# A change to a kernel

A Trainium2 kernel in raw Bass. Each change is traced through the code before it is run; then its result is given, and at the end why.

## The inputs

From the reference program:

~~~python
kernel_name = 'mk_adj_resnorm_d2_adj_r2_0e04cb'
~~~

The reference program's inputs, by name, type and shape:

~~~text
x: float32 [64, 128, 256]
adj: int32 [64, 128, 128]
L0_gnn_Wq: float32 [256, 256]
L0_gnn_Wk: float32 [256, 256]
L0_gnn_Wv: float32 [256, 256]
L0_gnn_Wo: float32 [256, 256]
L1_gnn_attn_w: float32 [3, 512]
L1_gnn_attn_b: float32 [3]
L1_gnn_W1: float32 [3, 256, 1024]
L1_gnn_b1: float32 [3, 1024]
L1_gnn_W2: float32 [3, 1024, 256]
L1_gnn_b2: float32 [3, 256]
L1_gnn_g1: float32 [3, 256]
L1_gnn_beta1: float32 [3, 256]
L1_gnn_g2: float32 [3, 256]
L1_gnn_beta2: float32 [3, 256]
~~~

## The kernel

This version passes the check below. Parts that the changes do not touch are left out, as marked.

~~~python
from contextlib import ExitStack
import concourse.bass as bass
from concourse import mybir
F32 = mybir.dt.float32
F32R = mybir.dt.float32r
I32 = mybir.dt.int32
ALU = mybir.AluOpType
ACT = mybir.ActivationFunctionType
P = 128
GROUP = 4
EPS = 1e-5
MASKED = -1e30
FFB = [0, 1, 2, 0, 1, 2, 0, 1]
START = 1
LOWEST = -3.0e38
def split_product(pe, out, w, x, w_of, x_of, ks=(0, 1)):
    terms = [(a, b, k) for k in ks for a, b in ((0, 0), (0, 1), (1, 0))]
    for n, (a, b, k) in enumerate(terms):
        last = pe.matmul(out, w_of(w[a], k), x_of(x[b], k), start=(n == 0 and k == 0),
                         stop=(n == len(terms) - 1 and k == 1))
    return last
def gnn_kernel(nc, x_in, adj, Wq, Wk, Wv, Wo, attn_w, attn_b, W1, b1, W2, b2, g1, beta1, g2, beta2, out):
    B, N, D = x_in.shape
    L, F = b1.shape
    NH = 8
    DK = D // NH
    KT = D // P
    FT = F // P
    NG = B // GROUP
    TOK = GROUP * N
    T = L * NG
    SCALE = 1.0 / float(DK) ** 0.5
    assert N == P and KT == 2 and TOK == 512 and FT == 8 and NG % 2 == 0
    hist = nc.dram_tensor("hist", [T + NG, GROUP, N, D], F32).ap()
    mask_hist = nc.dram_tensor("mask_hist", [NG, GROUP, N, N], F32).ap()
# ... lines 36 to 42 left out
    def block_of(dram, t):
        return dram[bass.ds(t, 1)].rearrange("o j p d -> p (o j) d")
    with ExitStack() as whole:
        def tensor_maker(ctx, stage=""):
            return lambda name, shape, dt=F32: ctx.enter_context(nc.sbuf_tensor(stage + name, shape, dt))
        def sem_maker(ctx):
            return lambda *names: [ctx.enter_context(nc.semaphore(n)) for n in names]
        sb, sems = tensor_maker(whole), sem_maker(whole)
        ps = whole.enter_context(nc.psum_tensor("ps", [P, 8, 512], F32))
# ... lines 52 to 65 left out
        XW = D + 2
# ... lines 67 to 73 left out
        mv_out, ln_chain, ln_out = sems("mv_out", "ln_chain", "ln_out")
        ident_set, const_ld, w_ld, aff_set = sems("ident_set", "const_ld", "w_ld", "aff_set")
        stored = sems("stored_even", "stored_odd")
        def load_w1(e, layer):
            e.dma_start(w1_raw[:], W1[bass.ds(layer, 1)].rearrange("o (k p) f -> p (o k) f", p=P)).then_inc(w_ld, 16)
        def load_w2(e, layer):
            e.dma_start(w2_raw[:], W2[bass.ds(layer, 1)].rearrange("o (m p) d -> p (o m) d", p=P)).then_inc(w_ld, 16)
        def load_step(e, t, par, half):
# ... lines 82 to 86 left out
            e.dma_start(ab[par][:], attn_b[bass.ds(l, 1)].rearrange("(a o) -> a o", o=1).to_broadcast([P, 1])).then_inc(m_ld[par], 16)
            e.dma_start(gmask[par][:], block_of(mask_hist, t & (NG - 1))).then_inc(m_ld[par], 16)
        fence_dve = sb("fence_dve", [P, 192])
        holds = {"dve": 0, "pool": 0}
        fence_pool = sb("fence_pool", [P, 192])
        def hold_dve(e, sem, value):
            e.wait_ge(sem, value)
            n = holds["dve"] = holds["dve"] + 1
            e.memset(fence_dve[:, n:n + 1], 0.0)
        def hold_pool(e, sem, value):
            e.wait_ge(sem, value)
            n = holds["pool"] = holds["pool"] + 1
            e.tensor_tensor(fence_pool[:, n:n + 1], half_neg[:, 0:1], half_neg[:, 0:1], ALU.add)
        def layernorm_on_pool(e, chain, n0, stats, inv, y, dest, done=None):
            e.tensor_tensor(inv[:, 0, :], stats[:, :, 1], eps[:], ALU.add).then_inc(chain, 1)
            e.tensor_scalar(inv[:, 1, :], stats[:, :, 0], -1.0, None, ALU.mult).then_inc(chain, 1)
            e.wait_ge(chain, n0 + 1)
            e.tensor_tensor(inv[:, 2, :], inv[:, 0, :], half_neg[:], ALU.pow).then_inc(chain, 1)
            e.wait_ge(chain, n0 + 3)
            e.tensor_tensor(inv[:, 3, :], inv[:, 1, :], inv[:, 2, :], ALU.mult).then_inc(chain, 1)
            hold_pool(e, chain, n0 + 4)
            for j in range(GROUP):
                last = e.tensor_scalar(dest[:, j, :], y[:, j, 0:D], inv[:, 2, j:j + 1], inv[:, 3, j:j + 1],
                                       ALU.mult, ALU.add)
            last.then_inc(chain if done is None else done, 1)
        def ln_group(e, t, par):
            e.wait_ge(mv_out, t + 1)
            layernorm_on_pool(e, ln_chain, 4 * t, mv[par], inv, y[par], xo[par], ln_out)
            e.wait_ge(ln_out, START + t + 1)
        with ExitStack() as ctx:
            sb = tensor_maker(ctx, "att_")
            w_raw = sb("w_raw", [P, 4, KT, D])
            w_hi = sb("w_hi", [P, 4, KT, D], F32R)
            w_lo = sb("w_lo", [P, 4, KT, D], F32R)
# ... lines 121 to 129 left out
            v = [sb(f"v{i}", [P, GROUP, D]) for i in range(2)]
            probs = [sb(f"probs{i}", [P, NH, N]) for i in range(2)]
            probsT = sb("probsT", [P, NH, N])
            peak = [sb(f"peak{i}", [P, NH]) for i in range(2)]
            neg_peak = [sb(f"neg_peak{i}", [P, NH]) for i in range(2)]
            den = [sb(f"den{i}", [P, NH]) for i in range(2)]
            rden = sb("rden", [P, NH])
            rden_cols = sb("rden_cols", [P, NH, DK])
            rdenT = sb("rdenT", [P, KT, N])
            att = sb("att", [P, KT, N])
            attT = [sb("attT_hi", [P, KT, N], F32R), sb("attT_lo", [P, KT, N], F32R)]
            stats = sb("a_stats", [P, GROUP, 6])
            wa_ld = sems("wqk_ld", "wvo_ld")
            wa_split, xq_ld = sems("wa_split", "xq_ld")
            x_ld = sems("x_ld_even", "x_ld_odd")
            (masks_made, xT_made, xT_hi_out, xT_lo_out, proj_made, proj_out, s_made, scored, peaked, exped,
             pT_made, pT_out_b, pT_out_a, pv_made, den_inv, rden_out, rdenT_made, rdenT_out, att_out,
             attT_hi_out, attT_lo_out, wo_made, y_out, bn_out, eye_made, eye_added) = sems(
                "masks_made", "xT_made", "xT_hi_out", "xT_lo_out", "proj_made", "proj_out", "s_made", "scored",
                "peaked", "exped", "pT_made", "pT_out_b", "pT_out_a", "pv_made", "den_inv", "rden_out",
                "rdenT_made", "rdenT_out", "att_out", "attT_hi_out", "attT_lo_out", "wo_made", "y_out", "bn_out",
                "eye_made", "eye_added")
            S = ps[:, 0:4, 0:2 * N]
            A = [ps[:, 4, :], ps[:, 5, :]]
            PB = [ps[:, 6, :], ps[:, 7, :]]
            def steps(e, body, first=0):
                with e.Fori(first, NG // 2 - 1) as q:
                    for par in range(2):
                        body(q, par, True, True)
                body(NG // 2 - 1, 0, True, False)
                body(NG // 2 - 1, 1, False, False)
            def graphs(q, par, a1):
                t = 2 * q + par
                for j in range(GROUP):
                    if j + 2 < GROUP:
                        yield j, GROUP * t + j, True, (True, t, par, j + 2)
                    else:
                        yield j, GROUP * t + j, a1 or j + 1 < GROUP, (a1, t + 1, 1 - par, j + 2 - GROUP)
            block = ctx.enter_context(nc.Block())
            @block.sync
            def _(e):
                def load(t, par):
                    e.dma_start(xl[par][:], block_of(x_g, t)).then_inc(x_ld[par], 16)
                    e.dma_start(adjl[par][:], block_of(adj_g, t)).then_inc(x_ld[par], 16)
                for sem in stored + mask1_st:
                    e.sem_inc(sem, START)
                e.dma_start(xq[:], block_of(x_g, 0)).then_inc(xq_ld, 16)
                for n, w in ((0, Wq), (1, Wk)):
                    e.dma_start(w_raw[:, n], w.rearrange("(k p) n -> p k n", p=P)).then_inc(wa_ld[0], 16)
                load(0, 0)
                load(1, 1)
                e.wait_ge(xT_made, 2)
                e.dma_start(xq[:], block_of(x_g, 1)).then_inc(xq_ld, 16)
                load_w1(e, 0)
                load_w2(e, 0)
                def body(q, par, more):
                    t = 2 * q + par
                    if more:
                        e.wait_ge(xT_made, 2 * (t + 2))
                        e.dma_start(xq[:], block_of(x_g, t + 2)).then_inc(xq_ld, 16)
                    e.wait_ge(masks_made, 2 * (t + 1))
                    e.dma_start(block_of(mask_hist, t), mask1[par][:]).then_inc(mask1_st[par], 16)
                    if more:
                        e.wait_ge(y_out, START + GROUP * (t + 1))
                        load(t + 2, par)
                    if not isinstance(t, int) or t < NG - 1:
                        e.wait_ge(ln_out, START + t + 1)
                        e.dma_start(block_of(hist, t), xo[par][:]).then_inc(stored[par], 16)
                with e.Fori(0, NG // 2 - 1) as q:
                    for par in range(2):
                        body(q, par, True)
                for t in range(2):
                    e.wait_ge(mask1_st[t], START + 16)
                    load_step(e, t, t, 0)
                body(NG // 2 - 1, 0, False)
                body(NG // 2 - 1, 1, False)
                for par in range(2):
                    e.wait_ge(mask1_st[par], START + 16 * (NG // 2))
            @block.gpsimd
            def _(e):
                e.memset(ident[:], 0.0).then_inc(eye_made, 1)
                e.wait_ge(eye_made, 1)
                e.affine_select(out=ident[:], in_=ident[:], compare_op=ALU.not_equal, fill=1.0, base=0,
                                pattern=[[-1, P]], channel_multiplier=1).then_inc(ident_set, 1)
                e.memset(eps[:], EPS)
                e.memset(half_neg[:], -0.5).then_inc(eye_made, 1)
                e.sem_inc(ln_out, START)
                e.wait_ge(eye_made, 2)
                e.wait_ge(ident_set, 1)
                def make_masks(q1, par, t1):
                    hold_pool(e, x_ld[par], 32 * (q1 + 1))
                    e.tensor_scalar(mask[par][:], adjl[par][:], 0.0, MASKED, ALU.is_equal, ALU.mult).then_inc(masks_made, 1)
                    e.tensor_scalar(adj_f[:], adjl[par][:], 1.0, None, ALU.mult).then_inc(eye_added, 1)
                    e.wait_ge(eye_added, 2 * t1 + 1)
                    for j in range(GROUP):
                        ins = e.tensor_tensor(eye_sum[:, j, :], adj_f[:, j, :], ident[:], ALU.add)
                    ins.then_inc(eye_added, 1)
                    hold_pool(e, eye_added, 2 * t1 + 2)
                    hold_pool(e, mask1_st[par], START + 16 * q1)
                    e.tensor_scalar(mask1[par][:], eye_sum[:], 0.0, MASKED, ALU.is_le, ALU.mult).then_inc(masks_made, 1)
                make_masks(0, 0, 0)
                e.wait_ge(const_ld, 16 * (5 + 3 * L))
                e.tensor_tensor(affine[:, :, 2, :], affine[:, :, 1, :], b2_rows[:], ALU.add).then_inc(aff_set, 1)
                def body(q, par, a1, a2):
                    t = 2 * q + par
                    if a1:
                        e.wait_ge(masks_made, 2 * (t + 1))
                        e.wait_ge(peaked, GROUP * t + 1)
                        make_masks(q + (par + 1) // 2, 1 - par, t + 1)
                    if isinstance(t, int) and t == NG - 1:
                        return
                    e.wait_ge(stored[par], START + 16 * q)
                    ln_group(e, t, par)
                steps(e, body)
            @block.tensor
            def _(e):
                e.wait_ge(ident_set, 1)
                def transpose_x(t1, k):
                    if k == 0:
                        e.wait_ge(xq_ld, 16 * (t1 + 1))
                    if not isinstance(t1, int) or t1:
                        e.wait_ge(proj_out, 6 * t1 - 1 + k)
                    for j in range(GROUP):
                        mm = e.transpose(A[k][:, j * N:(j + 1) * N], xq[:, j, k * P:(k + 1) * P], ident[:])
                    mm.then_inc(xT_made, 1)
                def project(t1, par, n, parts=(0, 1)):
                    bank = A[n % 2]
                    if n == 0 and 0 in parts:
                        e.wait_ge(xT_hi_out, 2 * (t1 + 1))
                        e.wait_ge(xT_lo_out, 2 * (t1 + 1))
                    if n >= 2 and 0 in parts:
                        e.wait_ge(proj_out, 6 * t1 + n - 1)
                    if n < 4:
                        mm = split_product(e, bank, (w_hi, w_lo), xT,
# ... lines 264 to 271 left out
                    if 1 in parts:
                        mm.then_inc(proj_made, 1)
                def scores(i, par, j):
                    for h in range(NH):
                        r, c = h % 4, h // 4
                        rows = slice(DK * r, DK * (r + 1))
                        mm = e.matmul(S[:, r, c * N:(c + 1) * N], qk[par][rows, 2 * c, j * N:(j + 1) * N],
                                      qk[par][rows, 2 * c + 1, j * N:(j + 1) * N], start=True, stop=True)
                    mm.then_inc(s_made, 1)
                def fill(t, par, j, half, a1, a2, parts=(0, 1)):
                    if j < 3 and a1:
                        project(t + 1, 1 - par, 2 * j + half, parts)
                    if j == 3 and half == 0 and a2:
                        for k in parts:
                            transpose_x(t + 2, k)
                def body(q, par, a1, a2):
                    t = 2 * q + par
                    for j, i, _, (has2, t2, par2, j2) in graphs(q, par, a1):
                        e.wait_ge(exped, 2 * i + 1)
                        e.wait_ge(rdenT_out, START + i)
                        for h in range(4, 8):
                            mm = e.transpose(PB[1][:, (h - 4) * N:(h - 3) * N], probs[j % 2][:, h, :], ident[:])
                        mm.then_inc(pT_made, 1)
                        fill(t, par, j, 0, a1, a2, parts=(0,))
                        e.wait_ge(exped, 2 * i + 2)
                        e.wait_ge(y_out, START + i)
                        for h in range(4):
                            mm = e.transpose(PB[0][:, h * N:(h + 1) * N], probs[j % 2][:, h, :], ident[:])
                        mm.then_inc(pT_made, 1)
                        fill(t, par, j, 0, a1, a2, parts=(1,))
                        e.wait_ge(pT_out_b, i + 1)
                        e.wait_ge(rden_out, i + 1)
                        for k in range(KT):
                            mm = e.transpose(PB[1][:, k * N:(k + 1) * N],
                                             rden_cols[:, 4 * k:4 * k + 4].rearrange("p h d -> p (h d)"), ident[:])
                        mm.then_inc(rdenT_made, 1)
                        e.wait_ge(pT_out_a, i + 1)
                        for h in range(NH):
                            rows = slice(DK * (h % 4), DK * (h % 4 + 1))
                            mm = e.matmul(PB[0][rows, h // 4 * N:(h // 4 + 1) * N], v[par][:, j, h * DK:(h + 1) * DK],
                                          probsT[:, h, :], start=True, stop=True)
                        mm.then_inc(pv_made, 1)
                        if has2:
                            e.wait_ge(scored, i + 2)
                            if j2 == 0:
                                e.wait_ge(proj_out, 6 * t2 + 4)
                            scores(i + 2, par2, j2)
                        fill(t, par, j, 1, a1, a2)
                        e.wait_ge(attT_hi_out, i + 1)
                        e.wait_ge(attT_lo_out, i + 1)
                        split_product(e, PB[0][:, 0:D], attT, (w_hi, w_lo), lambda x, k: x[:, k, :],
                                      lambda w, k: w[:, 3, k, :]).then_inc(wo_made, 1)
                for k in range(KT):
                    transpose_x(0, k)
                for n in range(6):
                    e.wait_ge(wa_split, 2 if n < 4 else 4)
                    project(0, 0, n)
                scores(0, 0, 0)
                for k in range(KT):
                    transpose_x(1, k)
                e.wait_ge(scored, 1)
                scores(1, 0, 1)
                steps(e, body)
            @block.scalar
            def _(e):
                e.sem_inc(rdenT_out, START)
                for n, w in ((2, Wv), (3, Wo)):
                    e.dma_start(w_raw[:, n], w.rearrange("(k p) n -> p k n", p=P)).then_inc(wa_ld[1], 16)
                def on_all(c):
                    return c.rearrange("(o l) d -> o l d", o=1).to_broadcast([P, L, D])
                def xT_hi(t1, k):
                    e.wait_ge(xT_made, 2 * t1 + k + 1)
                    e.copy(xT[0][:, k, :], A[k]).then_inc(xT_hi_out, 1)
                def proj_copy(t1, par, n):
                    e.wait_ge(proj_made, 6 * t1 + n + 1)
                    dest = qk[par][:, n, :] if n < 4 else v[par][:, 2 * (n - 4):2 * (n - 3), :].rearrange("p j d -> p (j d)")
                    e.copy(dest, A[n % 2]).then_inc(proj_out, 1)
                def exps(i, b, half):
                    for h in range(4 - 4 * half, 8 - 4 * half):
                        ins = e.activation(probs[b][:, h, :], probs[b][:, h, :], ACT.Exp, bias=neg_peak[b][:, h:h + 1],
                                           scale=SCALE, accum_out=den[b][:, h:h + 1])
                    ins.then_inc(exped, 1)
                def body(q, par, a1, a2):
                    t = 2 * q + par
                    for j, i, has1, _ in graphs(q, par, a1):
                        if j > 0 and a1:
                            proj_copy(t + 1, 1 - par, 2 * (j - 1))
                            proj_copy(t + 1, 1 - par, 2 * (j - 1) + 1)
                        e.wait_ge(pT_made, 2 * i + 1)
                        e.copy(probsT[:, 4:8, :].rearrange("p h n -> p (h n)"), PB[1]).then_inc(pT_out_b, 1)
                        if j == 3 and a2:
                            for k in range(KT):
                                xT_hi(t + 2, k)
                        if has1 and j < 3:
                            e.wait_ge(peaked, i + 2)
                            exps(i + 1, (j + 1) % 2, 0)
                        e.wait_ge(rdenT_made, i + 1)
                        e.copy(rdenT[:], PB[1][:, 0:D].rearrange("p (k n) -> p k n", k=KT)).then_inc(rdenT_out, 1)
                        if has1:
                            if j == 3:
                                e.wait_ge(peaked, i + 2)
                                exps(i + 1, (j + 1) % 2, 0)
                            exps(i + 1, (j + 1) % 2, 1)
                for k in range(KT):
                    xT_hi(0, k)
                for n, c in ((0, g1), (1, beta1), (3, g2), (4, beta2)):
                    e.dma_start(affine[:, :, n, :], on_all(c)).then_inc(const_ld, 16)
                e.dma_start(b2_rows[:], on_all(b2)).then_inc(const_ld, 16)
                with nc.allow_non_contiguous_dma(reason="columns of b1, once"):
                    for l in range(L):
                        e.dma_start(b1_cols[:, l, :], b1[l].rearrange("(m p) -> p m", p=P)).then_inc(const_ld, 16)
                        e.dma_start(g1_cols[:, l, :], g1[l].rearrange("(k p) -> p k", p=P)).then_inc(const_ld, 16)
                        e.dma_start(beta1_cols[:, l, :], beta1[l].rearrange("(k p) -> p k", p=P)).then_inc(const_ld, 16)
                for n in range(6):
                    proj_copy(0, 0, n)
                for k in range(KT):
                    xT_hi(1, k)
                e.wait_ge(peaked, 1)
                exps(0, 0, 0)
                exps(0, 0, 1)
                steps(e, body)
            @block.vector
            def _(e):
                e.sem_inc(y_out, START)
                def split_weights(n):
                    pair = slice(2 * n, 2 * n + 2)
                    e.wait_ge(wa_ld[n], 32)
                    e.tensor_copy(w_hi[:, pair], w_raw[:, pair]).then_inc(wa_split, 1)
                    e.wait_ge(wa_split, 2 * n + 1)
                    e.tensor_tensor(w_lo[:, pair], w_raw[:, pair], w_hi[:, pair].bitcast(F32), ALU.subtract).then_inc(wa_split, 1)
                def xT_lo(t1):
                    for k in range(KT):
                        e.wait_ge(xT_hi_out, 2 * t1 + k + 1)
                        e.tensor_tensor(xT[1][:, k, :], A[k], xT[0][:, k, :].bitcast(F32), ALU.subtract).then_inc(xT_lo_out, 1)
                def masked_scores(i, t_, par, j, between=None, at=NH):
                    if j == 0:
                        e.wait_ge(masks_made, 2 * t_ + 1)
                    hold_dve(e, s_made, i + 1)
                    for h in range(NH):
                        if h == at:
                            between()
                        r, c = h % 4, h // 4
                        ins = e.tensor_tensor_reduce(out=probs[j % 2][:, h, :], in0=S[:, r, c * N:(c + 1) * N],
                                                     in1=mask[par][:, j, :], scale=1.0, scalar=LOWEST,
                                                     op0=ALU.add, op1=ALU.max, accum_out=peak[j % 2][:, h:h + 1])
                    ins.then_inc(scored, 1)
                    if between and at == NH:
                        between()
                    e.wait_ge(scored, i + 1)
                    e.tensor_scalar(neg_peak[j % 2][:], peak[j % 2][:], -SCALE, None, ALU.mult).then_inc(peaked, 1)
                def statistics(i, par, j):
                    e.wait_ge(y_out, START + i + 1)
                    e.bn_stats(stats[:, j, :], y[par][:, j, :]).then_inc(bn_out, 1)
                    if j == GROUP - 1:
                        hold_dve(e, bn_out, i + 1)
                        for n in range(GROUP):
                            ins = e.bn_aggr(mv[par][:, n, :], stats[:, n, :])
                        ins.then_inc(mv_out, 1)
                def body(q, par, a1, a2, before=True):
                    t = 2 * q + par
                    for j, i, _, (has2, t2, par2, j2) in graphs(q, par, a1):
                        e.wait_ge(exped, 2 * i + 2)
                        e.reciprocal(rden[:], den[j % 2][:]).then_inc(den_inv, 1)
                        e.wait_ge(den_inv, i + 1)
                        e.tensor_copy(rden_cols[:], rden[:].rearrange("p (h o) -> p h o", o=1)
                                      .to_broadcast([P, NH, DK])).then_inc(rden_out, 1)
                        e.wait_ge(pT_made, 2 * i + 2)
                        e.tensor_copy(probsT[:, 0:4, :].rearrange("p h n -> p (h n)"), PB[0]).then_inc(pT_out_a, 1)
                        if j == 0 and before:
                            statistics(i - 1, 1 - par, GROUP - 1)
                        if j == 3 and a2:
                            xT_lo(t + 2)
                        e.wait_ge(rdenT_out, START + i + 1)
                        e.wait_ge(pv_made, i + 1)
                        e.scalar_tensor_tensor(out=att[:].rearrange("p k n -> p (k n)"), in0=PB[0][:, 0:D], scalar=0.0,
                                               in1=rdenT[:].rearrange("p k n -> p (k n)"), op0=ALU.max, op1=ALU.mult).then_inc(att_out, 1)
                        e.wait_ge(att_out, i + 1)
                        e.tensor_copy(attT[0][:], att[:]).then_inc(attT_hi_out, 1)
                        e.wait_ge(attT_hi_out, i + 1)
                        e.tensor_tensor(attT[1][:], att[:], attT[0][:].bitcast(F32), ALU.subtract).then_inc(attT_lo_out, 1)
                        if j == 0 and before:
                            e.wait_ge(ln_out, START + t - 1)
                        if j == 0:
                            e.wait_ge(x_ld[par], 32 * (q + 1))
                        def residual(i=i, j=j):
                            e.wait_ge(wo_made, i + 1)
                            e.tensor_tensor(y[par][:, j, :], PB[0][:, 0:D], xl[par][:, j, :], ALU.add).then_inc(y_out, 1)
                        if has2:
                            masked_scores(i + 2, t2, par2, j2, residual, at=4 if j == GROUP - 1 else NH)
                        else:
                            residual()
                        if j < GROUP - 1:
                            statistics(i, par, j)
                split_weights(0)
                xT_lo(0)
                split_weights(1)
# ... lines 468 to 470 left out
                body(0, 0, True, True, before=False)
                body(0, 1, True, True)
                steps(e, body, first=1)
                statistics(B - 1, 1, GROUP - 1)
        with ExitStack() as ctx:
            sb = tensor_maker(ctx, "gnn_")
            W = [sb("w1_hi", [P, KT, F], F32R), sb("w1_lo", [P, KT, F], F32R)]
            V = [sb("w2_hi", [P, FT, D], F32R), sb("w2_lo", [P, FT, D], F32R)]
# ... lines 479 to 519 left out
            AGG = [ps[:, 5, :], ps[:, 6, :]]
            TB = ps[:, 7, :]
            shift, z = [TB[:, GROUP * i:GROUP * (i + 1)] for i in range(2)]
            e2 = TB
            HT = [TB, AGG[0]]
            FIRST = (L - 1) * NG
            def steps(e, body, new_layer=lambda l: None, peel_layer_end=False, peel_last_layer=False):
                pairs = NG // 2
                with e.Fori(0, L - 1) as l:
                    new_layer(l)
                    with e.Fori(0, pairs - peel_layer_end) as p:
                        for par in range(2):
                            body(l * pairs + p, par, 3, False, 0)
                    if peel_layer_end:
                        for par in range(2):
                            body(l * pairs + (pairs - 1), par, 3, par == 1, 0)
                new_layer(L - 1)
                first = (L - 1) * pairs
                if peel_last_layer:
                    for par in range(2):
                        body(first, par, 3, False, 1 + par)
                with e.Fori(first + peel_last_layer, L * pairs - 2) as q:
                    for par in range(2):
                        body(q, par, 3, False, 3 if peel_last_layer else 0)
                for t in range(T - 4, T):
                    body(t // 2, t % 2, T - 1 - t, False, 3)
            def ahead(q, par, d):
                return 2 * q + (par + d), (par + d) % 2, q + (par + d) // 2
            block = ctx.enter_context(nc.Block())
            @block.sync
            def _(e):
                def load_fin(t, par):
                    e.dma_start(fin[par][:], block_of(hist, t - FIRST)).then_inc(fin_ld[par], 16)
                def load_ahead(q, par):
                    _, _, h1 = ahead(q, par, 1)
                    t3, p3, h3 = ahead(q, par, 3)
                    e.wait_ge(y1_out, GROUP * (2 * q + par + 2))
                    load_step(e, t3, p3, h3)
                def store_x(q, par):
                    t = 2 * q + par
                    e.wait_ge(x_out, t + 1)
                    e.dma_start(block_of(hist, t + NG), xo[par][:]).then_inc(stored[par], 16)
                def store_out(q, par):
                    t = 2 * q + par
                    n = t - FIRST
                    half = q - FIRST // 2
                    e.wait_ge(fin_out, START + n + 1)
                    e.dma_start(block_of(out_g, n), fin[par][:]).then_inc(out_stored[par], 16)
                    if not isinstance(q, int) or t + 2 < T:
                        e.wait_ge(out_stored[par], 16 * (half + 1))
                        load_fin(t + 2, par)
                e.wait_ge(ln_out, START + NG)
                e.dma_start(block_of(hist, NG - 1), xo[1][:]).then_inc(stored[1], 16)
                for t in range(2):
                    e.dma_start(fin[t][:], block_of(hist, t)).then_inc(fin_ld[t], 16)
                e.wait_ge(y1_out, GROUP)
                load_step(e, 2, 0, 1)
                pairs = NG // 2
                def pair_of_steps(q):
                    load_ahead(q, 1)
                    store_x(q, 0)
                    load_ahead(q + 1, 0)
                    store_x(q, 1)
                load_ahead(0, 0)
                with e.Fori(0, L - 1) as l:
                    pair_of_steps(l * pairs)
                    e.wait_ge(w1_split, 2 * (l + 1))
                    load_w1(e, l + 1)
                    pair_of_steps(l * pairs + 1)
                    e.wait_ge(w2_split, 2 * (l + 1))
                    load_w2(e, l + 1)
                    with e.Fori(2, pairs) as p:
                        pair_of_steps(l * pairs + p)
                first = (L - 1) * pairs
                load_ahead(first, 1)
                with e.Fori(first + 1, L * pairs - 2) as q:
                    for par in range(2):
                        load_ahead(q, par)
                        store_out(q - 1, par)
                load_ahead(L * pairs - 2, 0)
                for t in range(T - 6, T):
                    store_out(t // 2, t % 2)
                for par in range(2):
                    e.wait_ge(stored[par], START + 16 * T // 2)
                    e.wait_ge(out_stored[par], 16 * NG // 2)
# ... lines 605 to 614 left out
                def row(l, n):
                    return affine[:, bass.ds(l, 1), n, :].rearrange("p o d -> p (o d)")
# ... lines 617 to 666 left out
                def body(q, par, more, layer_end, final):
                    if more >= 1:
                        t1, p1, _ = ahead(q, par, 1)
                        ln_attention(t1, p1)
                    if final >= 2:
                        t1, p1, _ = ahead(q, par, -1)
                        final_factors(t1, p1, final == 3)
                    if layer_end:
                        split_w2_lo(layer_of(2 * q + par + 1))
                    ln_ffn(2 * q + par, par, q, final >= 1)
                    if final >= 1:
                        final_sum(2 * q + par, par, q)
# ... lines 679 to 720 left out
                def body(q, par, more, layer_end, final):
                    t = 2 * q + par
                    t1, p1, _ = ahead(q, par, 1)
                    e.wait_ge(hT_hi_out, 2 * (t + 1))
                    e.wait_ge(hT_lo_out, 2 * (t + 1))
                    if more >= 1:
                        probs_T(t1)
                    e.wait_ge(w1_split, 2 * (layer_of(t) + 1))
                    for m in range(FT):
                        if m >= 3:
                            e.wait_ge(g_lo_out, FT * t + m - 2)
                        split_product(e, FF1[FFB[m]], W, hT, lambda w, k: w[:, k, m * P:(m + 1) * P],
                                      lambda x_, k: x_[:, k, :]).then_inc(ff1_made, 1)
                        if more >= 1:
                            for j in {0: (0, 1), 3: (2,), 4: (3,)}.get(m, ()):
                                aggregate(t1, p1, j)
                        if more >= 2 and m == 5:
                            spread_sj(t + 2)
                    e.wait_ge(w2_split, 2 * (layer_of(t) + 1))
                    for j in range(GROUP):
                        ffn2(t, j, more)
# ... lines 742 to 757 left out
            def _(e):
                def copy_pT(t1):
                    e.wait_ge(pT_made, t1 + 1)
                    e.copy(pT[:].rearrange("p j n -> p (j n)"), TB).then_inc(pT_out, 1)
                def exps(t2):
                    e.wait_ge(bias_out, t2 + 1)
                    for j in range(GROUP):
                        e.activation(e1[:, j, :], u[:, j, :], ACT.Exp, bias=small[:, 2, j:j + 1])
                        ins = e.activation(e2[:, j * N:(j + 1) * N], u[:, j, :], ACT.Exp, bias=small[:, 3, j:j + 1], scale=0.2)
                    ins.then_inc(exp_out, 1)
                def gelu_table(n):
                    e.activation(warm[:, n:n + 1], half_neg[:, 0:1], ACT.Gelu)
                def hT_hi(t1):
                    l = layer_of(t1)
                    for k in range(KT):
                        gain, shift = g1_cols[:, bass.ds(l, 1), k], beta1_cols[:, bass.ds(l, 1), k]
                        e.wait_ge(hT_made, 2 * t1 + k + 1)
                        e.activation(hT[0][:, k, :], HT[k], ACT.Identity, bias=shift, scale=gain)
                        e.activation(HT[k], HT[k], ACT.Identity, bias=shift, scale=gain).then_inc(hT_hi_out, 1)
                def final_norm(t0, par):
                    e.wait_ge(norm3_out, START + t0 - FIRST + 1)
                    for j in range(GROUP):
                        ins = e.activation(fin[par][:, j, :], fin[par][:, j, :], ACT.Identity,
                                           bias=affine3[par][:, 1, j:j + 1], scale=affine3[par][:, 0, j:j + 1])
                    ins.then_inc(fin_out, 1)
                def split_w1_hi(l):
                    e.wait_ge(w_ld, 32 * (l + 1))
                    for k in range(KT):
                        e.copy(W[0][:, k, :], w1_raw[:, k, :]).then_inc(w1_hi_set, 1)
                def body(q, par, more, layer_end, final):
                    t = 2 * q + par
                    l = layer_of(t)
                    if par == 0:
                        gelu_table(0)
                    if more >= 1:
                        copy_pT(t + 1)
                    for m in range(FT):
                        e.wait_ge(ff1_made, 8 * t + m + 1)
                        bias = b1_cols[:, bass.ds(l, 1), m]
                        e.activation(g[0][:, m, :], FF1[FFB[m]], ACT.Gelu, bias=bias)
                        e.activation(FF1[FFB[m]], FF1[FFB[m]], ACT.Gelu, bias=bias).then_inc(gelu_out, 1)
                    if more >= 2:
                        exps(t + 2)
                    if final == 3:
                        final_norm(t - 2, par)
                    if layer_end:
                        split_w1_hi(layer_of(t + 1))
                    if more >= 1:
                        hT_hi(t + 1)
                        if par == 0:
                            gelu_table(1)
                split_w1_hi(0)
                exps(0)
                copy_pT(0)
                exps(1)
                hT_hi(0)
                steps(e, body, peel_layer_end=True, peel_last_layer=True)
                final_norm(T - 2, 0)
                final_norm(T - 1, 1)
# ... lines 817 to 863 left out
                def stats1(t1, j):
                    e.wait_ge(y1_out, GROUP * t1 + j + 1)
                    e.bn_stats(st1[:, j, :], y1[:, j, :]).then_inc(bn1_out, 1)
# ... lines 867 to 878 left out
                def stats2(t, j):
                    e.wait_ge(y2_out, START + GROUP * t + j + 1)
                    e.bn_stats(st2[:, j, :], y2[:, j, :]).then_inc(bn2_out, 1)
                def gelu_lo(t, m):
                    e.wait_ge(gelu_out, 8 * t + m + 1)
                    e.tensor_tensor(g[1][:, m, :], FF1[FFB[m]], g[0][:, m, :].bitcast(F32), ALU.subtract).then_inc(g_lo_out, 1)
# ... lines 885 to 900 left out
                def split_w1_lo(l, k):
                    e.wait_ge(w1_hi_set, KT * l + k + 1)
                    e.tensor_tensor(W[1][:, k, :], w1_raw[:, k, :], W[0][:, k, :].bitcast(F32), ALU.subtract).then_inc(w1_split, 1)
                def body(q, par, more, layer_end, final):
                    t = 2 * q + par
                    t1, p1, _ = ahead(q, par, 1)
                    t2, p2, h2 = ahead(q, par, 2)
                    t3, p3, h3 = ahead(q, par, 3)
                    for m in range(FT):
                        gelu_lo(t, m)
                        if more >= 1 and m == 0:
                            e.wait_ge(n1_out, t1)
                        if more >= 1 and m < GROUP:
                            residual1(t1, p1, m)
                        if more >= 1 and 1 <= m <= GROUP:
                            stats1(t1, m - 1)
                        if more >= 1 and m == GROUP:
                            mean_variance1(t1)
                        if more >= 2 and m == 5:
                            masked_sums(t2, p2, h2)
                        if more >= 2 and m == 6:
                            attention_shifts(t2, p2)
                    residual2(t, par, 0)
                    if final >= 2:
                        final_statistics(q, par)
                    if more >= 2:
                        probs_max(t2)
                    residual2(t, par, 1)
                    if layer_end:
                        split_w1_lo(layer_of(t1), 0)
                    if more >= 3:
                        attention_sums(t3, p3, h3, 0)
                        attention_sums(t3, p3, h3, 1)
                    residual2(t, par, 2)
                    if layer_end:
                        split_w1_lo(layer_of(t1), 1)
                    if more >= 1:
                        hT_lo(t1)
                    if more >= 3:
                        attention_sums(t3, p3, h3, 2)
                        attention_sums(t3, p3, h3, 3)
                    for j in range(3):
                        stats2(t, j)
                    residual2(t, par, 3)
                    stats2(t, 3)
                    hold_dve(e, bn2_out, GROUP * (t + 1))
                    for j in range(GROUP):
                        ins = e.bn_aggr(mv2[:, j, :], st2[:, j, :])
                    ins.then_inc(mv2_out, 1)
# ... lines 950 to 977 left out
def kernel(**inputs):
# ... lines 979 to 986 left out
    for name in names:
        a = np.ascontiguousarray(inputs[name])
        arrays[f"in_{name}"] = a
        args.append(nc.dram_tensor(f"in_{name}", a.shape, mybir.dt.from_np(a.dtype), kind="ExternalInput").ap())
    out = nc.dram_tensor("out", arrays["in_x"].shape, F32, kind="ExternalOutput").ap()
# ... lines 992 to 995 left out
~~~

## The check

Each version is built for the chip and then run in the instruction-level simulator with its race detector on. The run must end, and the outputs must be finite and agree with the reference within bounds. A version can fail by a data race, a semaphore race, a deadlock, NaN or inf, wrong values, a read of memory that it has not written, or a refusal by the build. The simulator fills memory that was never written with NaN and refuses most reads of bytes that still belong to an earlier tile.

## Change 1, to the kernel above

~~~diff
--- before.py
+++ after.py
@@ -130,7 +130,6 @@
             v = [sb(f"v{i}", [P, GROUP, D]) for i in range(2)]
             probs = [sb(f"probs{i}", [P, NH, N]) for i in range(2)]
             probsT = sb("probsT", [P, NH, N])
-            peak = [sb(f"peak{i}", [P, NH]) for i in range(2)]
             neg_peak = [sb(f"neg_peak{i}", [P, NH]) for i in range(2)]
             den = [sb(f"den{i}", [P, NH]) for i in range(2)]
             rden = sb("rden", [P, NH])
@@ -142,14 +141,15 @@
             wa_ld = sems("wqk_ld", "wvo_ld")
             wa_split, xq_ld = sems("wa_split", "xq_ld")
             x_ld = sems("x_ld_even", "x_ld_odd")
-            (masks_made, xT_made, xT_hi_out, xT_lo_out, proj_made, proj_out, s_made, scored, peaked, exped,
+            (masks_made, xT_made, xT_hi_out, xT_lo_out, proj_made, proj_out, s_made, scored, exped,
              pT_made, pT_out_b, pT_out_a, pv_made, den_inv, rden_out, rdenT_made, rdenT_out, att_out,
              attT_hi_out, attT_lo_out, wo_made, y_out, bn_out, eye_made, eye_added) = sems(
                 "masks_made", "xT_made", "xT_hi_out", "xT_lo_out", "proj_made", "proj_out", "s_made", "scored",
-                "peaked", "exped", "pT_made", "pT_out_b", "pT_out_a", "pv_made", "den_inv", "rden_out",
+                "exped", "pT_made", "pT_out_b", "pT_out_a", "pv_made", "den_inv", "rden_out",
                 "rdenT_made", "rdenT_out", "att_out", "attT_hi_out", "attT_lo_out", "wo_made", "y_out", "bn_out",
                 "eye_made", "eye_added")
             S = ps[:, 0:4, 0:2 * N]
+            WO = ps[:, 0, 0:D]
             A = [ps[:, 4, :], ps[:, 5, :]]
             PB = [ps[:, 6, :], ps[:, 7, :]]
             def steps(e, body, first=0):
@@ -218,7 +218,7 @@
                 e.wait_ge(ident_set, 1)
                 def make_masks(q1, par, t1):
                     hold_pool(e, x_ld[par], 32 * (q1 + 1))
-                    e.tensor_scalar(mask[par][:], adjl[par][:], 0.0, MASKED, ALU.is_equal, ALU.mult).then_inc(masks_made, 1)
+                    e.tensor_scalar(mask[par][:], adjl[par][:], 0.0, -MASKED, ALU.is_equal, ALU.mult).then_inc(masks_made, 1)
                     e.tensor_scalar(adj_f[:], adjl[par][:], 1.0, None, ALU.mult).then_inc(eye_added, 1)
                     e.wait_ge(eye_added, 2 * t1 + 1)
                     for j in range(GROUP):
@@ -234,7 +234,7 @@
                     t = 2 * q + par
                     if a1:
                         e.wait_ge(masks_made, 2 * (t + 1))
-                        e.wait_ge(peaked, GROUP * t + 1)
+                        e.wait_ge(scored, GROUP * t + 1)
                         make_masks(q + (par + 1) // 2, 1 - par, t + 1)
                     if isinstance(t, int) and t == NG - 1:
                         return
@@ -284,9 +284,17 @@
                     if j == 3 and half == 0 and a2:
                         for k in parts:
                             transpose_x(t + 2, k)
-                def body(q, par, a1, a2):
+                def output_product(i, has2):
+                    if has2:
+                        e.wait_ge(scored, i + 3)
+                    e.wait_ge(y_out, START + i)
+                    e.wait_ge(attT_hi_out, i + 1)
+                    e.wait_ge(attT_lo_out, i + 1)
+                    split_product(e, WO, attT, (w_hi, w_lo), lambda x, k: x[:, k, :],
+                                  lambda w, k: w[:, 3, k, :]).then_inc(wo_made, 1)
+                def body(q, par, a1, a2, before=True):
                     t = 2 * q + par
-                    for j, i, _, (has2, t2, par2, j2) in graphs(q, par, a1):
+                    for j, i, has1, (has2, t2, par2, j2) in graphs(q, par, a1):
                         e.wait_ge(exped, 2 * i + 1)
                         e.wait_ge(rdenT_out, START + i)
                         for h in range(4, 8):
@@ -294,11 +302,13 @@
                         mm.then_inc(pT_made, 1)
                         fill(t, par, j, 0, a1, a2, parts=(0,))
                         e.wait_ge(exped, 2 * i + 2)
-                        e.wait_ge(y_out, START + i)
+                        e.wait_ge(att_out, START + i)
                         for h in range(4):
                             mm = e.transpose(PB[0][:, h * N:(h + 1) * N], probs[j % 2][:, h, :], ident[:])
                         mm.then_inc(pT_made, 1)
                         fill(t, par, j, 0, a1, a2, parts=(1,))
+                        if j or before:
+                            output_product(i - 1, has1)
                         e.wait_ge(pT_out_b, i + 1)
                         e.wait_ge(rden_out, i + 1)
                         for k in range(KT):
@@ -313,14 +323,11 @@
                         mm.then_inc(pv_made, 1)
                         if has2:
                             e.wait_ge(scored, i + 2)
+                            e.wait_ge(y_out, START + i)
                             if j2 == 0:
                                 e.wait_ge(proj_out, 6 * t2 + 4)
                             scores(i + 2, par2, j2)
                         fill(t, par, j, 1, a1, a2)
-                        e.wait_ge(attT_hi_out, i + 1)
-                        e.wait_ge(attT_lo_out, i + 1)
-                        split_product(e, PB[0][:, 0:D], attT, (w_hi, w_lo), lambda x, k: x[:, k, :],
-                                      lambda w, k: w[:, 3, k, :]).then_inc(wo_made, 1)
                 for k in range(KT):
                     transpose_x(0, k)
                 for n in range(6):
@@ -331,7 +338,10 @@
                     transpose_x(1, k)
                 e.wait_ge(scored, 1)
                 scores(1, 0, 1)
-                steps(e, body)
+                body(0, 0, True, True, before=False)
+                body(0, 1, True, True)
+                steps(e, body, first=1)
+                output_product(B - 1, False)
             @block.scalar
             def _(e):
                 e.sem_inc(rdenT_out, START)
@@ -349,7 +359,7 @@
                 def exps(i, b, half):
                     for h in range(4 - 4 * half, 8 - 4 * half):
                         ins = e.activation(probs[b][:, h, :], probs[b][:, h, :], ACT.Exp, bias=neg_peak[b][:, h:h + 1],
-                                           scale=SCALE, accum_out=den[b][:, h:h + 1])
+                                           scale=-1.0, accum_out=den[b][:, h:h + 1])
                     ins.then_inc(exped, 1)
                 def body(q, par, a1, a2):
                     t = 2 * q + par
@@ -363,13 +373,13 @@
                             for k in range(KT):
                                 xT_hi(t + 2, k)
                         if has1 and j < 3:
-                            e.wait_ge(peaked, i + 2)
+                            e.wait_ge(scored, i + 2)
                             exps(i + 1, (j + 1) % 2, 0)
                         e.wait_ge(rdenT_made, i + 1)
                         e.copy(rdenT[:], PB[1][:, 0:D].rearrange("p (k n) -> p k n", k=KT)).then_inc(rdenT_out, 1)
                         if has1:
                             if j == 3:
-                                e.wait_ge(peaked, i + 2)
+                                e.wait_ge(scored, i + 2)
                                 exps(i + 1, (j + 1) % 2, 0)
                             exps(i + 1, (j + 1) % 2, 1)
                 for k in range(KT):
@@ -386,16 +396,25 @@
                     proj_copy(0, 0, n)
                 for k in range(KT):
                     xT_hi(1, k)
-                e.wait_ge(peaked, 1)
+                e.wait_ge(scored, 1)
                 exps(0, 0, 0)
                 exps(0, 0, 1)
                 steps(e, body)
             @block.vector
             def _(e):
                 e.sem_inc(y_out, START)
+                e.sem_inc(att_out, START)
                 def split_weights(n):
                     pair = slice(2 * n, 2 * n + 2)
                     e.wait_ge(wa_ld[n], 32)
+                    if n == 0:
+                        e.tensor_scalar(w_hi[:, 0], w_raw[:, 0], -SCALE, None, ALU.mult)
+                        e.tensor_copy(w_hi[:, 1], w_raw[:, 1]).then_inc(wa_split, 1)
+                        e.wait_ge(wa_split, 1)
+                        e.scalar_tensor_tensor(out=w_lo[:, 0], in0=w_raw[:, 0], scalar=-SCALE, in1=w_hi[:, 0].bitcast(F32),
+                                               op0=ALU.mult, op1=ALU.subtract)
+                        e.tensor_tensor(w_lo[:, 1], w_raw[:, 1], w_hi[:, 1].bitcast(F32), ALU.subtract).then_inc(wa_split, 1)
+                        return
                     e.tensor_copy(w_hi[:, pair], w_raw[:, pair]).then_inc(wa_split, 1)
                     e.wait_ge(wa_split, 2 * n + 1)
                     e.tensor_tensor(w_lo[:, pair], w_raw[:, pair], w_hi[:, pair].bitcast(F32), ALU.subtract).then_inc(wa_split, 1)
@@ -403,22 +422,16 @@
                     for k in range(KT):
                         e.wait_ge(xT_hi_out, 2 * t1 + k + 1)
                         e.tensor_tensor(xT[1][:, k, :], A[k], xT[0][:, k, :].bitcast(F32), ALU.subtract).then_inc(xT_lo_out, 1)
-                def masked_scores(i, t_, par, j, between=None, at=NH):
+                def masked_scores(i, t_, par, j):
                     if j == 0:
                         e.wait_ge(masks_made, 2 * t_ + 1)
                     hold_dve(e, s_made, i + 1)
                     for h in range(NH):
-                        if h == at:
-                            between()
                         r, c = h % 4, h // 4
                         ins = e.tensor_tensor_reduce(out=probs[j % 2][:, h, :], in0=S[:, r, c * N:(c + 1) * N],
-                                                     in1=mask[par][:, j, :], scale=1.0, scalar=LOWEST,
-                                                     op0=ALU.add, op1=ALU.max, accum_out=peak[j % 2][:, h:h + 1])
+                                                     in1=mask[par][:, j, :], scale=1.0, scalar=-LOWEST,
+                                                     op0=ALU.add, op1=ALU.min, accum_out=neg_peak[j % 2][:, h:h + 1])
                     ins.then_inc(scored, 1)
-                    if between and at == NH:
-                        between()
-                    e.wait_ge(scored, i + 1)
-                    e.tensor_scalar(neg_peak[j % 2][:], peak[j % 2][:], -SCALE, None, ALU.mult).then_inc(peaked, 1)
                 def statistics(i, par, j):
                     e.wait_ge(y_out, START + i + 1)
                     e.bn_stats(stats[:, j, :], y[par][:, j, :]).then_inc(bn_out, 1)
@@ -427,6 +440,13 @@
                         for n in range(GROUP):
                             ins = e.bn_aggr(mv[par][:, n, :], stats[:, n, :])
                         ins.then_inc(mv_out, 1)
+                def residual(q, i, par, j, before):
+                    if j == 0:
+                        if before:
+                            e.wait_ge(ln_out, START + 2 * q + par - 1)
+                        e.wait_ge(x_ld[par], 32 * (q + 1))
+                    e.wait_ge(wo_made, i + 1)
+                    e.tensor_tensor(y[par][:, j, :], WO, xl[par][:, j, :], ALU.add).then_inc(y_out, 1)
                 def body(q, par, a1, a2, before=True):
                     t = 2 * q + par
                     for j, i, _, (has2, t2, par2, j2) in graphs(q, par, a1):
@@ -437,7 +457,11 @@
                                       .to_broadcast([P, NH, DK])).then_inc(rden_out, 1)
                         e.wait_ge(pT_made, 2 * i + 2)
                         e.tensor_copy(probsT[:, 0:4, :].rearrange("p h n -> p (h n)"), PB[0]).then_inc(pT_out_a, 1)
-                        if j == 0 and before:
+                        if j:
+                            residual(q, i - 1, par, j - 1, before)
+                            statistics(i - 1, par, j - 1)
+                        elif before:
+                            residual(q + par - 1, i - 1, 1 - par, GROUP - 1, True)
                             statistics(i - 1, 1 - par, GROUP - 1)
                         if j == 3 and a2:
                             xT_lo(t + 2)
@@ -445,23 +469,12 @@
                         e.wait_ge(pv_made, i + 1)
                         e.scalar_tensor_tensor(out=att[:].rearrange("p k n -> p (k n)"), in0=PB[0][:, 0:D], scalar=0.0,
                                                in1=rdenT[:].rearrange("p k n -> p (k n)"), op0=ALU.max, op1=ALU.mult).then_inc(att_out, 1)
-                        e.wait_ge(att_out, i + 1)
+                        e.wait_ge(att_out, START + i + 1)
                         e.tensor_copy(attT[0][:], att[:]).then_inc(attT_hi_out, 1)
                         e.wait_ge(attT_hi_out, i + 1)
                         e.tensor_tensor(attT[1][:], att[:], attT[0][:].bitcast(F32), ALU.subtract).then_inc(attT_lo_out, 1)
-                        if j == 0 and before:
-                            e.wait_ge(ln_out, START + t - 1)
-                        if j == 0:
-                            e.wait_ge(x_ld[par], 32 * (q + 1))
-                        def residual(i=i, j=j):
-                            e.wait_ge(wo_made, i + 1)
-                            e.tensor_tensor(y[par][:, j, :], PB[0][:, 0:D], xl[par][:, j, :], ALU.add).then_inc(y_out, 1)
                         if has2:
-                            masked_scores(i + 2, t2, par2, j2, residual, at=4 if j == GROUP - 1 else NH)
-                        else:
-                            residual()
-                        if j < GROUP - 1:
-                            statistics(i, par, j)
+                            masked_scores(i + 2, t2, par2, j2)
                 split_weights(0)
                 xT_lo(0)
                 split_weights(1)
@@ -471,6 +484,7 @@
                 body(0, 0, True, True, before=False)
                 body(0, 1, True, True)
                 steps(e, body, first=1)
+                residual(NG // 2 - 1, B - 1, 1, GROUP - 1, True)
                 statistics(B - 1, 1, GROUP - 1)
         with ExitStack() as ctx:
             sb = tensor_maker(ctx, "gnn_")
~~~

### Trace

1. Inventory, in diff order.
 - `peak` and sem `peaked` go; `WO = ps[:, 0, 0:D]` is added (bank 0, inside `S`).
 - Pool: `mask` becomes +1e30; the gate moves to `scored`.
 - PE: `output_product` moves to the next iteration and writes `WO`; the `PB[0]` gate becomes `att_out`; `scores` also waits on `y_out`; two bodies are peeled, with a tail product.
 - ACT: `scale=-1.0`, waits on `scored`.
 - DVE: `att_out` starts at 1; the Wq split is scaled by -SCALE; min goes straight into `neg_peak`; `residual` is deferred one iteration, plus a tail residual.

2. Arithmetic. Is the softmax the same? Wq carries -SCALE, so `S` holds -SCALE·qk. Adding +1e30 where adj is 0 and taking min from 3e38 gives `neg_peak` = -max(scaled score). ACT computes exp(-1.0·probs + neg_peak) = exp(s - max). A masked entry gives exp(-1e30 + small) = 0; a fully masked row gives exp(0) = 1 throughout, uniform. The split is `w_hi` = round(-SCALE·w), `w_lo` = (w·-SCALE) - w_hi, a correct residue. The n-to-weight mapping in `project` is partly left out, but `scores` multiplies `qk` 2c by 2c+1, and one factor scaled once suffices if the projections alternate Wq and Wk. The values hold.

3. Split ordering. `tensor_scalar(w_hi[:, 0]...)` carries no increment; `tensor_copy(w_hi[:, 1]...)` increments `wa_split`, and `wait_ge(wa_split, 1)` follows. DVE is strict FIFO, so the later completion covers the earlier one. The second pair ends at 2, which PE awaits for n < 4. `split_weights(1)` awaits 3 after its own increment. Counts are 1, 2, 3, 4 as before. Operands are SBUF, one scalar immediate, outputs F32R, a dtype that DVE already writes here; all start on partition 0, so there is no quadrant mismatch.

4. Bank 0: product against scores. In iteration i PE runs `output_product(i - 1, has1)`, which waits `scored >= i+2`.
 - i=1: needs 3. The prologue gives 2 (lines partly left out; PE's `scores(1)` implies both), and DVE iteration 0 ends with `masked_scores(2)`, giving 3. Its `s_made` 3 comes from PE iteration 0.
 - Middle i: the scores in the banks are those of graph i+1, read by then.
 - i=B-1: `has1` is False and there is no scored wait. Could graph B-1 be unread? PE already awaited `exped >= 2(B-1)+1`, and ACT's exps awaited `scored >= B`. Closed.

5. Bank 0: the other direction. `scores(i+2)` must not overwrite `WO` before `residual(i-1)`. PE waits `y_out >= START + i`; residual k makes y_out START+k+1, so START+i means residual i-1 is done. At i=0 the value is START, supplied by `sem_inc`. `output_product(i-1)` waits START+i-1, so residual i-2 is done. Row-tiled scores in bank 0 and the full-array product are separated by `scored` or `y_out`, so neither engines nor row tiles collide there.

6. `PB[0]`. The transposes of graph i now wait `att_out >= START + i`, with att(k) raising it to START+k+1. That is exactly att(i-1), the last reader of `PB[0]` now that the product lives elsewhere. The `probsT` copy precedes att on DVE. DVE's own wait became `START + i + 1`, which matches. The `sem_inc` sits at the head of DVE's stream, ahead of all atts.

7. `rdenT` lost the y_out gate. ACT writes rdenT(i) after `rdenT_made` i+1; PE issues those transposes after its wait on att(i-1), so the old rdenT has been read. `rden_cols`(i+1) is written after DVE awaited `rdenT_out` START+i+1, which follows PE's read.

8. `att`/`attT`, single buffers. Product i-1 reads attT during iteration i, while DVE in the same iteration overwrites it. Order on DVE: `residual(q, i - 1, ...)` awaits `wo_made >= i` before att(i) and the attT writes. At i=0 no product is pending; the `before=False` flags agree on both engines. Closed by `wo_made`.

9. `neg_peak`, `den`, `probs`. masked_scores(i+2) overwrites parity i%2 after DVE awaited `exped` 2i+2 and `pT_made` 2i+2: exps(i) and the transposes are over. ACT reads neg_peak(i+1) after `scored` i+2, attached to the last head; the first seven heads complete before it on the FIFO engine. den(i) is read before masked_scores(i+2). The removed DVE self-wait on `scored` served only the removed reader of `peak`.

10. Masks. Pool writes mask[1-par] for t+1 after `scored >= 4t+1`; the last reader of that buffer was graph 4t-1, i.e. scored 4t. Enough.

11. Deadlock walk.
 - DVE iteration i: copy after `pT_made` 2i+2, then awaits `wo_made` i. PE issued pT, perhaps `fill`, then the product, whose needs (attT i, scored i+2, y_out START+i-1) all come from DVE iteration i-1.
 - PE's `scores(i+2)` needs residual i-1; DVE does it before waiting on `pv_made`. No cycle.
 - j=3: `xT_lo(t+2)` waits on ACT's xT_hi, fed by both transposes in `fill` ahead of the product.
 - Loads: x(t+2) goes out at y_out START+4(t+1), now reached in iteration 4(t+1); its masks are needed at the end of iteration 4(t+1)+2. xq(t+2) waits behind ln_out START+t, whose statistics arrive in iteration 4t; it is used in 4t+3. In time.

12. Deferred residual indices. j=1..3: `residual(q, i-1, par, j-1)`; j=0: group `1-par`, slot 3, where q is unused. y[par] reuse: slot 0 waits `ln_out >= START + t - 1`, so LN of t-2 is done; t=1 needs START. `x_ld[par]` 32(q+1) is right, and xl reload still follows all four y_out. bn_out grows one per graph, so `hold_dve(e, bn_out, i + 1)` fits.

13. Tail. PE's `output_product(B - 1, False)` waits y_out START+B-1 and attT B; DVE's last residual waits `wo_made` B, then statistics gives `mv_out` NG. The next phase finds y and mv complete. PE peels t=0,1, and `steps(first=1)` continues at q=1, as DVE already did.

14. Weighing. No fault emerged. The riskiest new access is `WO` inside score bank 0; it is closed by `wait_ge(scored, i + 3)` in `output_product` and `wait_ge(y_out, START + i)` before `scores`. Residual doubt: ALU.min as the reduce op, on which the Trainium skill does not say, and the left-out prologue lines. The forecast is a pass.

Verdict before the run: it passes the check (chance of passing: 88 in 100).

### Result

The version passed the check.

## Why change 1 passed

A near version failed with a data race:

~~~text
PsumBankConflict: PSUM bank conflict (core 0): Activation READ(ps) and the earlier PE WRITE(ps) both use PSUM bank 1, partitions 0-31, and nothing orders them: the earlier instruction is PE instruction #106 and engine Activation is only synchronized with PE instructions through #96.
Prior Instruction I-479 :  PE Matmult out=[dt.float32@ps_set+512:[[4096, 128], [1, 128]]] in=[dt.float32@att_qk0_set+66304:[[2048, 32], [1, 128]], dt.float32@att_qk0_set+65792:[[2048, 32], [1, 128]]] start_tensor_calc=True stop_tensor_calc=True tile_size=(32, 128) tile_position=(32, 0) 
[cut]
~~~

From that version to this one (the hunks that bear on the fault; 2 others are left out):

~~~diff
--- before.py
+++ after.py
@@ -150,7 +150,5 @@
                 "eye_made", "eye_added")
             S = ps[:, 0:4, 0:2 * N]
-            PV = ps[:, 0, 2 * N:2 * N + D]
-            RD = ps[:, 1, 2 * N:2 * N + D]
-            WO = ps[:, 2, 2 * N:2 * N + D]
+            WO = ps[:, 0, 0:D]
             A = [ps[:, 4, :], ps[:, 5, :]]
             PB = [ps[:, 6, :], ps[:, 7, :]]
@@ -287,5 +285,8 @@
                         for k in parts:
                             transpose_x(t + 2, k)
-                def output_product(i):
+                def output_product(i, has2):
+                    if has2:
+                        e.wait_ge(scored, i + 3)
+                    e.wait_ge(y_out, START + i)
                     e.wait_ge(attT_hi_out, i + 1)
                     e.wait_ge(attT_lo_out, i + 1)
@@ -294,31 +295,34 @@
                 def body(q, par, a1, a2, before=True):
                     t = 2 * q + par
-                    for j, i, _, (has2, t2, par2, j2) in graphs(q, par, a1):
+                    for j, i, has1, (has2, t2, par2, j2) in graphs(q, par, a1):
                         e.wait_ge(exped, 2 * i + 1)
+                        e.wait_ge(rdenT_out, START + i)
                         for h in range(4, 8):
                             mm = e.transpose(PB[1][:, (h - 4) * N:(h - 3) * N], probs[j % 2][:, h, :], ident[:])
                         mm.then_inc(pT_made, 1)
                         fill(t, par, j, 0, a1, a2, parts=(0,))
-                        if j or before:
-                            output_product(i - 1)
                         e.wait_ge(exped, 2 * i + 2)
+                        e.wait_ge(att_out, START + i)
                         for h in range(4):
                             mm = e.transpose(PB[0][:, h * N:(h + 1) * N], probs[j % 2][:, h, :], ident[:])
                         mm.then_inc(pT_made, 1)
                         fill(t, par, j, 0, a1, a2, parts=(1,))
+                        if j or before:
+                            output_product(i - 1, has1)
+                        e.wait_ge(pT_out_b, i + 1)
                         e.wait_ge(rden_out, i + 1)
                         for k in range(KT):
-                            mm = e.transpose(RD[:, k * N:(k + 1) * N],
+                            mm = e.transpose(PB[1][:, k * N:(k + 1) * N],
                                              rden_cols[:, 4 * k:4 * k + 4].rearrange("p h d -> p (h d)"), ident[:])
                         mm.then_inc(rdenT_made, 1)
-                        e.wait_ge(pT_out_b, i + 1)
                         e.wait_ge(pT_out_a, i + 1)
                         for h in range(NH):
                             rows = slice(DK * (h % 4), DK * (h % 4 + 1))
-                            mm = e.matmul(PV[rows, h // 4 * N:(h // 4 + 1) * N], v[par][:, j, h * DK:(h + 1) * DK],
+                            mm = e.matmul(PB[0][rows, h // 4 * N:(h // 4 + 1) * N], v[par][:, j, h * DK:(h + 1) * DK],
                                           probsT[:, h, :], start=True, stop=True)
                         mm.then_inc(pv_made, 1)
                         if has2:
                             e.wait_ge(scored, i + 2)
+                            e.wait_ge(y_out, START + i)
                             if j2 == 0:
                                 e.wait_ge(proj_out, 6 * t2 + 4)
@@ -372,5 +377,5 @@
                             exps(i + 1, (j + 1) % 2, 0)
                         e.wait_ge(rdenT_made, i + 1)
-                        e.copy(rdenT[:], RD.rearrange("p (k n) -> p k n", k=KT)).then_inc(rdenT_out, 1)
+                        e.copy(rdenT[:], PB[1][:, 0:D].rearrange("p (k n) -> p k n", k=KT)).then_inc(rdenT_out, 1)
                         if has1:
                             if j == 3:
@@ -460,9 +466,9 @@
                         if j == 3 and a2:
                             xT_lo(t + 2)
-                        e.wait_ge(rdenT_out, i + 1)
+                        e.wait_ge(rdenT_out, START + i + 1)
                         e.wait_ge(pv_made, i + 1)
-                        e.scalar_tensor_tensor(out=att[:].rearrange("p k n -> p (k n)"), in0=PV, scalar=0.0,
+                        e.scalar_tensor_tensor(out=att[:].rearrange("p k n -> p (k n)"), in0=PB[0][:, 0:D], scalar=0.0,
                                                in1=rdenT[:].rearrange("p k n -> p (k n)"), op0=ALU.max, op1=ALU.mult).then_inc(att_out, 1)
-                        e.wait_ge(att_out, i + 1)
+                        e.wait_ge(att_out, START + i + 1)
                         e.tensor_copy(attT[0][:], att[:]).then_inc(attT_hi_out, 1)
                         e.wait_ge(attT_hi_out, i + 1)
~~~

The riskiest edit puts `WO = ps[:, 0, 0:D]` into score bank 0. Two waits keep it right. `e.wait_ge(scored, i + 3)` in `output_product` makes DVE finish reading the scores in that bank before the product is written. `e.wait_ge(y_out, START + i)` before `scores(i + 2, par2, j2)` makes the residual finish reading `WO` before new scores land.

The near version put `RD` in the upper half of bank 1. ACT copied it after `rdenT_made`, but PE could go on to `scores(i + 2, ...)`, gated in those lines only by `scored` and `proj_out`. Score row r=1 writes bank 1. The message names that write, at `ps_set+512` with `tile_position=(32, 0)`: PE #106, while ACT is synchronized only through #96. The columns are disjoint, but the deciding rule, from the message and the PSUM page, goes by bank and partitions.

Here `RD` becomes `PB[1]`, bank 7, which scores never write. Its next overwrite waits on `e.wait_ge(rdenT_out, START + i)`. `PV` (bank 0, read by DVE) and the old `WO` (bank 2, written without a `scored` wait) likely had the same kind of exposure; not run.

The trace in hindsight. The forecast was right. Steps 4 and 5 decided it: product i-1 waits `scored` at i+2, and scores of graph i+2 wait `y_out` at START+i. Steps 6 and 7 add the order on `PB[0]` and `rdenT`. Step 2 rested on the left-out part of `project` for the weight order, and step 4 partly on the left-out DVE prologue. The pass settles, for the build and the simulator, the doubt about `ALU.min` as reduce op and the prologue lines. It measures nothing on a chip. The trace never followed bank 7 explicitly; `pT_out_b` and `rdenT_out` close it.

To carry over. When a PSUM result is moved into a bank that other matmuls write, check for every reader on another engine that PE waits for that read before its next write anywhere in the bank on those partitions; disjoint columns do not help.
